# A change to a kernel

A Trainium2 kernel in Tile. Each change is traced through the code before it is run; then its result is given, and at the end why.

## The inputs

From the reference program:

~~~python
kernel_name = 'mk_adj_preln_d2_adj_512_3d8471'
def setup_inputs(seed: int = 0):
    np.random.seed(seed)
    _w = jnp.asarray
    def _rec_inputs():
        import jax
        import jax.numpy as jnp
        _gk = jax.random.key(seed)
        x = -0.0003929 + 0.9999 * jax.random.normal(jax.random.fold_in(_gk, 1), (64, 256, 512), jnp.float32)
        _a = jax.random.bernoulli(jax.random.fold_in(_gk, 2), 0.0625, (256, 256))
        _a = jnp.logical_or(_a, jnp.swapaxes(_a, -1, -2))
        _a = jnp.logical_or(_a, jnp.eye(256, dtype=bool))
        _af = _a.astype(jnp.float32)
        _af = _af * jax.random.uniform(jax.random.fold_in(_gk, 3), (256, 256), jnp.float32, 0.05, 1)
        adj = _af
        return x, adj
    x, adj = _rec_inputs()
    def _L0_gnn_setup():
        import jax, jax.numpy as jnp
        import numpy as np
        B, N, D, O = (8, 4096, 512, 512)
        key = jax.random.key(seed)
        k1, k2, k3, k4 = jax.random.split(key, 4)
        x = jax.random.normal(k1, (B, N, D), dtype=jnp.float32)
        adj = jax.random.uniform(k2, (N, N), dtype=jnp.float32)
        weight = jax.random.normal(k3, (D, O), dtype=jnp.float32) * 0.02
        bias = jax.random.normal(k4, (O,), dtype=jnp.float32) * 0.02
        return {'x': x, 'adj': adj, 'weight': weight, 'bias': bias}
    _L0_gnn_all = _L0_gnn_setup()
    _L0_gnn_in = {k: v for k, v in _L0_gnn_all.items() if k in ('weight', 'bias', )}
    del _L0_gnn_all
    def _L1_gnn_setup():
        import jax, jax.numpy as jnp
        import numpy as np
        B, N, D, H = (4, 2048, 512, 8)
        HD = D // H
        key = jax.random.key(seed)
        ks = jax.random.split(key, 10)
        x = jax.random.normal(ks[0], (B, N, D), dtype=jnp.float32)
        adj = (jax.random.uniform(ks[1], (N, N)) < 0.1).astype(jnp.float32)
        s = 1.0 / np.sqrt(D)
        Wq = jax.random.normal(ks[2], (D, D), dtype=jnp.float32) * s
        Wk = jax.random.normal(ks[3], (D, D), dtype=jnp.float32) * s
        Wv = jax.random.normal(ks[4], (D, D), dtype=jnp.float32) * s
        Wo = jax.random.normal(ks[5], (D, D), dtype=jnp.float32) * s
        bq = jnp.zeros((D,), jnp.float32)
        bk = jnp.zeros((D,), jnp.float32)
        bv = jnp.zeros((D,), jnp.float32)
        bo = jnp.zeros((D,), jnp.float32)
        return {'x': x, 'adj': adj, 'Wq': Wq, 'bq': bq, 'Wk': Wk, 'bk': bk, 'Wv': Wv, 'bv': bv, 'Wo': Wo, 'bo': bo}
    _L1_gnn_all = _L1_gnn_setup()
    _L1_gnn_in = {k: v for k, v in _L1_gnn_all.items() if k in ('Wq', 'bq', 'Wk', 'bk', 'Wv', 'bv', 'Wo', 'bo', )}
    del _L1_gnn_all
    return {
        "x": x,
        "adj": adj,
        "L0_gnn_weight": _L0_gnn_in["weight"],
        "L0_gnn_bias": _L0_gnn_in["bias"],
        "L1_gnn_Wq": _L1_gnn_in["Wq"],
        "L1_gnn_bq": _L1_gnn_in["bq"],
        "L1_gnn_Wk": _L1_gnn_in["Wk"],
        "L1_gnn_bk": _L1_gnn_in["bk"],
        "L1_gnn_Wv": _L1_gnn_in["Wv"],
        "L1_gnn_bv": _L1_gnn_in["bv"],
        "L1_gnn_Wo": _L1_gnn_in["Wo"],
        "L1_gnn_bo": _L1_gnn_in["bo"],
    }
~~~

## The kernel

This version passes the check below. Parts that the changes do not touch are left out, as marked.

~~~python
from contextlib import ExitStack
import concourse.bass as bass
import concourse.tile as tile
from concourse import mybir
from concourse.masks import make_identity
from concourse._compat import with_exitstack
F32 = mybir.dt.float32
I32 = mybir.dt.int32
AF = mybir.ActivationFunctionType
ALU = mybir.AluOpType
AX = mybir.AxisListType
P = 128
EPS = 1e-5
SCALE = 1.0 / 8.0
MASKED = -1000000000.0
BOUND = 1.0e22
def load_weight(nc, pool, w, name):
    t = pool.tile([P, w.shape[0] // P, w.shape[1]], F32, name=name)
    nc.sync.dma_start(t, w.rearrange("(c p) o -> p c o", p=P))
    return t
def load_row(queue, pool, b, name):
    t = pool.tile([P, b.shape[0]], F32, name=name)
    queue.dma_start(t, bass.AP(tensor=b.tensor, offset=b.offset, ap=[[0, P], [1, b.shape[0]]]))
    return t
def load_column(nc, pool, b, name):
    t = pool.tile([P, b.shape[0] // P], F32, name=name)
    nc.sync.dma_start(t, b.rearrange("(c p) -> p c", p=P))
    return t
def moments(nc, pool, mv, t, src, name):
    st = pool.tile([P, nc.vector.BN_STATS_DIM], F32, tag="st", name=f"st_{name}_{t}")
    nc.vector.bn_stats(st, src)
    nc.vector.bn_aggr(mv[:, t, :], st)
def norm_scales(nc, pool, mhalf, mv, name):
    n = mv.shape[1]
    rs = pool.tile([P, n], F32, tag="rs", name=f"rs_{name}")
    nb = pool.tile([P, n], F32, tag="nb", name=f"nb_{name}")
    nc.gpsimd.tensor_scalar(rs, mv[:, :, 1], EPS, None, op0=ALU.add)
    nc.gpsimd.tensor_tensor(rs, rs, mhalf[:, :n], op=ALU.pow)
    nc.gpsimd.tensor_scalar(nb, mv[:, :, 0], -1.0, None, op0=ALU.mult)
    nc.gpsimd.tensor_tensor(nb, nb, rs, op=ALU.mult)
    return rs, nb
def general_path(tc, x, adj, w0, b0, wq, bq, wk, bk, wv, bv, wo, bo, out):
    nc = tc.nc
    B, N, D = x.shape
    H, HD = 8, D // 8
    DC, NT, HP = D // P, N // P, H // 2
    with ExitStack() as ctx:
        const = ctx.enter_context(tc.tile_pool(name="g_const", bufs=1))
        act = ctx.enter_context(tc.tile_pool(name="g_act", bufs=1))
        att = ctx.enter_context(tc.tile_pool(name="g_att", bufs=2))
        small = ctx.enter_context(tc.tile_pool(name="g_small", bufs=2))
        psum = ctx.enter_context(tc.tile_pool(name="g_psum", bufs=1, space=bass.MemoryType.PSUM))
        adj_sb = const.tile([P, NT, N], F32, name="g_adj")
# ... lines 54 to 64 left out
        ident = const.tile([P, P], F32, name="g_ident")
        make_identity(nc, ident)
        mhalf = const.tile([P, NT], F32, name="g_mhalf")
        nc.vector.memset(mhalf, -0.5)
        adjT = const.tile([P, NT, N], F32, name="g_adjT")
        pa = psum.tile([P, NT, N], F32, tag="mm", name="g_pa", bufs=2)
# ... lines 71 to 74 left out
        mask = const.tile([P, NT, N], F32, name="g_mask")
# ... lines 76 to 78 left out
        def body(i):
            xt = act.tile([P, NT, D], F32, name="g_xt")
            nc.sync.dma_start(xt, x[bass.ds(i, 1)].rearrange("b (t p) d -> p (b t) d", p=P))
            mv = small.tile([P, NT, 2], F32, name="g_mv0")
# ... lines 83 to 85 left out
            h = act.tile([P, NT, D], F32, name="g_h")
            for t in range(NT):
                nc.scalar.activation(h[:, t, :], xt[:, t, :], AF.Relu, bias=nb[:, t:t + 1], scale=rs[:, t:t + 1])
            nc.gpsimd.tensor_tensor(xt, xt, b0_r[:, None, :].to_broadcast([P, NT, D]), op=ALU.add)
            yT = act.tile([P, DC, N], F32, name="g_yT")
            for d in range(DC):
                ps = psum.tile([P, N], F32, tag="mm", name=f"g_py{d}", bufs=2)
# ... lines 93 to 96 left out
            x1 = act.tile([P, NT, D], F32, name="g_x1")
            mv = small.tile([P, NT, 2], F32, name="g_mv1")
            for t in range(NT):
                ps = psum.tile([P, D], F32, tag="mm", name=f"g_pw{t}", bufs=2)
# ... lines 101 to 106 left out
            h1T = act.tile([P, DC, N], F32, name="g_h1T")
            for t in range(NT):
                h1 = act.tile([P, D], F32, name="g_h1")
                nc.scalar.activation(h1, x1[:, t, :], AF.Relu, bias=nb[:, t:t + 1], scale=rs[:, t:t + 1])
                ps = psum.tile([P, DC, P], F32, tag="mm", name=f"g_ph{t}", bufs=2)
                for d in range(DC):
                    nc.tensor.transpose(ps[:, d, :], h1[:, d * P:(d + 1) * P], ident)
                nc.vector.tensor_copy(h1T[:, :, t * P:(t + 1) * P], ps)
            nc.gpsimd.tensor_tensor(x1, x1, bo_r[:, None, :].to_broadcast([P, NT, D]), op=ALU.add)
            qk = []
            for w, bias, n in ((wq_sb, bq_c, "q"), (wk_sb, bk_c, "k")):
                o = act.tile([P, HP, N], F32, name=f"g_{n}T")
                for m in range(HP):
                    ps = psum.tile([P, N], F32, tag="mm", name=f"g_p{n}{m}", bufs=2)
# ... lines 121 to 125 left out
            v = act.tile([P, NT, D], F32, name="g_v")
            for t in range(NT):
                ps = psum.tile([P, D], F32, tag="mm", name=f"g_pv{t}", bufs=2)
# ... lines 129 to 132 left out
            oT = act.tile([P, HP, N], F32, name="g_oT")
            for hp in range(HP):
                ps = psum.tile([P, 2, NT * N], F32, tag="sc", name=f"g_sc{hp}")
# ... lines 136 to 140 left out
                a = att.tile([P, 2 * NT, N], F32, tag="a", name=f"g_a{hp}")
                nc.vector.scalar_tensor_tensor(a.rearrange("p (j t) m -> p j (t m)", j=2), ps, SCALE, mask_b,
                                               op0=ALU.mult, op1=ALU.add)
                nmax = small.tile([P, 2 * NT], F32, name="g_nmax")
                nc.vector.tensor_reduce(nmax, a, AX.X, ALU.max, negate=True)
                den = small.tile([P, 2 * NT], F32, name="g_den")
# ... lines 147 to 149 left out
                rden = small.tile([P, 2 * NT], F32, name="g_rden")
                nc.vector.reciprocal(rden, den)
                for i4 in range(2 * NT):
                    nc.gpsimd.tensor_scalar(a[:, i4, :], a[:, i4, :], rden[:, i4:i4 + 1], None, op0=ALU.mult)
                po = psum.tile([P, N], F32, tag="po", name=f"g_po{hp}")
                aT = att.tile([P, 2, NT, N], F32, tag="aT", name=f"g_aT{hp}")
                for j in range(2):
                    ps = psum.tile([P, NT, N], F32, tag="mm", name=f"g_tr{hp}{j}", bufs=2)
# ... lines 158 to 166 left out
            for t in range(NT):
                ps = psum.tile([P, D], F32, tag="mm", name=f"g_pp{t}", bufs=2)
# ... lines 169 to 192 left out
):
    nc = tc.nc
    B, N, D = x.shape
    H, HD = 8, D // 8
    DC = D // P
    NT = N // P
    GB = 2
    T = GB * NT
    GN = GB * N
    NG = B // GB
    HQ = 2
    HF = D // 2
    assert (N, D, HD, GN) == (256, 512, 64, 512)
    keep = ctx.enter_context(tc.tile_pool(name="keep", bufs=1))
    stats = keep.tile([P, 2, NG * HQ], F32, name="stats")
    flag = keep.tile([1, 1], I32, name="flag")
    main = ExitStack()
    const = main.enter_context(tc.tile_pool(name="const", bufs=1))
    dram = main.enter_context(tc.tile_pool(name="between", bufs=1, space=bass.MemoryType.DRAM))
    xpool = main.enter_context(tc.tile_pool(name="x", bufs=4))
    act = main.enter_context(tc.tile_pool(name="act", bufs=1))
    tmp = main.enter_context(tc.tile_pool(name="tmp", bufs=3))
    small = main.enter_context(tc.tile_pool(name="small", bufs=4))
    psum = main.enter_context(tc.tile_pool(name="psum", bufs=1, space=bass.MemoryType.PSUM))
    main.enter_context(tc.manual_schedule())
    free_banks, bank_of, whole = list(range(8)), {}, [False] * 8
    def bank(shape, name, seed=None):
        i = next(i for i in free_banks if seed is None or whole[i])
        free_banks.remove(i)
        t = psum.tile(shape, F32, tag=f"bank{i}", name=name)
        bank_of[id(t)] = (i, t)
        if seed is not None:
            nc.scalar.copy(t, seed[:, None, :].to_broadcast(shape))
        return t
    def give(t, all_written=True):
        i = bank_of.pop(id(t))[0]
        free_banks.append(i)
        whole[i] = all_written
    clock, later, entered = [0], [], [0]
    def after(delay, fn, *args):
        entered[0] += 1
        later.append((clock[0] + delay, entered[0], fn, args))
    def tick():
        clock[0] += 1
        due = sorted((e for e in later if e[0] <= clock[0]), key=lambda e: e[:2])
        later[:] = [e for e in later if e[0] > clock[0]]
        for _, _, fn, args in due:
            fn(*args)
    X, H0, Q, K, V, OT = {}, {}, {}, {}, {}, {}
    NI = P // 32
    def by_block(dram_k, i):
        return dram_k.rearrange("(i t b) d -> i b t d", i=NI, t=NT)[i]
    def blocks_of(xt, i, k):
        return xt[32 * i:32 * i + 32, k * NT:(k + 1) * NT, :]
    def load(g):
        X[g] = xpool.tile([P, T, D], F32, tag="x", name=f"x_{g}")
        for k in range(GB):
            for i in range(NI):
                nc.sync.dma_start(blocks_of(X[g], i, k), by_block(x[g * GB + k], i))
    def quarter(xt, i, k):
        return xt[:, k * NT:(k + 1) * NT, i * HF:(i + 1) * HF]
    X1 = [dram.tile([GB, N, D], F32, name=f"residual_{g}") for g in range(NG)]
    HT = [dram.tile([P, DC, NI, GB, N // NI], F32, name=f"hidden_{g}") for g in range(NG)]
    load(0)
    adj_r = tmp.tile([P, NT, N], F32, tag="u", name="adj_r")
# ... lines 258 to 261 left out
    ident = const.tile([P, P], F32, name="ident")
    make_identity(nc, ident)
    mhalf = const.tile([P, T], F32, name="mhalf")
    nc.vector.memset(mhalf, -0.5)
    ones = const.tile([P, HD], F32, name="ones")
    nc.vector.memset(ones, 1.0)
    adjT = const.tile([P, NT, N], F32, name="adjT")
    def turn_adjacency():
        adj_p = tmp.tile([P, NT, N], F32, tag="u", name="adj_p")
        for u in range(NT):
            nc.vector.tensor_copy(adj_p[:, u, :].rearrange("p (t i b) -> p i t b", i=NI, t=NT),
                                  adj_r[:, u, :].rearrange("p (i t b) -> p i t b", i=NI, t=NT))
        pa = bank([P, NT, N], "pa")
        for t in range(NT):
            for u in range(NT):
                nc.tensor.transpose(pa[:, t, u * P:(u + 1) * P],
                                    adj_p[:, u, t * P:(t + 1) * P], ident)
        nc.vector.tensor_copy(adjT, pa)
        give(pa, False)
    maskT = const.tile([P, NT, N], F32, name="maskT")
    maskT_f = maskT.rearrange("p k n -> p (k n)")
    top = const.tile([P, N], F32, name="top")
    top_b = top[:, None, :].to_broadcast([P, 2 * NT, N])
    def masks():
        adj_sb = tmp.tile([P, NT, N], F32, tag="u", name="adj_sb")
# ... lines 287 to 301 left out
        rowmax = small.tile([P, NT], F32, tag="rowmax", name="rowmax", bufs=1)
        nc.vector.tensor_reduce(rowmax, adj_sb, AX.X, ALU.max)
        spread = tmp.tile([P, NT, P], F32, tag="u", name="spread")
# ... lines 305 to 312 left out
    def load_layer1(n):
        w, bias = {"q": (wq, bq), "k": (wk, bk), "v": (wv, bv), "o": (wo, bo)}[n]
        if n in "qk":
            L1[n] = load_weight(nc, const, w, f"w{n}_sb"), load_column(nc, const, bias, f"b{n}_c")
        elif n == "v":
            L1[n] = load_weight(nc, const, w, "wv_sb"), None
        else:
            bv_c = const.tile([P, DC], F32, name="bv_c")
            wo_sb = const.tile([P, DC, D], F32, name="wo_sb")
# ... lines 322 to 328 left out
    def out_bias():
        wo_sb, bo_r, bv_c = L1["o"]
        bvb = tmp.tile([P, DC, P], F32, tag="u", name="bvb")
        nc.vector.tensor_copy(bvb, bv_c[:, :, None].to_broadcast([P, DC, P]))
        yield
        ps = bank([P, D], "pbo")
        for d in range(DC):
            nc.tensor.matmul(ps, bvb[:, d, :], wo_sb[:, d, :], start=(d == 0), stop=(d == DC - 1))
        nc.vector.tensor_tensor(bo_r, ps, bo_r, op=ALU.add)
        give(ps)
        split_bias(bo_r)
    W = {}
    def weight_sums(eng, w, n, spread=None):
        def part(i, j):
            return w[:, 2 * j:2 * j + 2, i * HF:(i + 1) * HF]
        s = {m: const.tile([P, 2, HF], F32, name=f"w{n}_{m}") for m in ("s1", "s2", "s4")}
        ops = ((s["s1"], part(1, 0), part(1, 1), ALU.add), (s["s2"], s["s1"], part(0, 0), ALU.subtract),
               (part(1, 0), part(0, 0), part(1, 0), ALU.subtract), (s["s4"], part(0, 1), s["s2"], ALU.subtract))
        for i, (o, p, q, op) in enumerate(ops):
            todo = lambda o=o, p=p, q=q, op=op: eng.tensor_tensor(o, p, q, op=op)
            if spread is None:
                todo()
            else:
                after(spread[i], todo)
        W[n] = dict(s, a11=part(0, 0), a12=part(0, 1), a22=part(1, 1), s3=part(1, 0))
    class Halves:
        def __init__(self, name, tokens, which):
            self.tokens = tokens
            self.t = {n: act.tile([P, 2, N], F32, tag=f"{n}{which}", name=f"{n}_{name}")
                      for n in ("t1", "t2", "t3", "t4")}
        def operand(self, n, c=slice(0, 2)):
            if n[0] == "t":
                return self.t[n][:, c, :]
            j, k = int(n[1]) - 1, int(n[2]) - 1
            return self.tokens[k][:, 2 * j:2 * j + 2, :][:, c, :]
        def sums(self, eng, which=("t1", "t2", "t3", "t4"), c=slice(0, 2)):
            args = {"t1": ("b12", "b11"), "t2": ("b22", "t1"), "t3": ("b22", "b12"), "t4": ("b21", "t2")}
            for n in which:
                p, q = args[n]
                eng.tensor_tensor(self.t[n][:, c, :], self.operand(p, c), self.operand(q, c), op=ALU.subtract)
    def product(ps, s, a, halves, b, by_token, start=True, stop=True):
        for m in range(2):
            for c in range(2):
                w, y = s[a][:, c, :], halves.operand(b, c)
                lhs, rhs = (y[:, m * P:(m + 1) * P], w) if by_token else (w[:, m * P:(m + 1) * P], y)
                nc.tensor.matmul(ps[:, m, :], lhs, rhs, start=(start and m + c == 0), stop=(c == 1),
                                 skip_group_check=True)
    def project(s, halves, by_token, name, place, first, done=None, seeds=()):
        def put(ps, i, k):
            first(place(i, k), ps, i)
        def more(ps, i, k):
            o = place(i, k)
            add(o, ps, o)
        def complete(i, k):
            if done:
                done(i, k)
        pa, pc = seeds or (bank([P, 2, N], f"{name}a"), None)
        product(pa, s, "a11", halves, "b11", by_token, start=not seeds, stop=False)
        put(pa, 0, 0)
# ... lines 388 to 393 left out
        yield
        product(pa, s, "s2", halves, "t2", by_token, start=False, stop=False)
        put(pa, 1, 0)
        yield
        pc = pc or bank([P, 2, N], f"{name}c")
        product(pc, s, "s3", halves, "t3", by_token, start=not seeds, stop=False)
        put(pc, 1, 1)
        yield
        product(pa, s, "s1", halves, "t1", by_token, start=False, stop=False)
        more(pa, 1, 1)
        complete(1, 1)
        yield
        product(pc, s, "a22", halves, "t4", by_token, start=False)
        more(pc, 1, 0)
        give(pc)
# ... lines 409 to 415 left out
    ONCE = {"a12": "b21", "a22": "t4", "s4": "b22"}
    FIRST2 = 2
    W2, spare = {}, []
    def block_sums(n):
        todo = []
        for a in ONCE:
            w = W[n][a]
            def part(i, j):
                return w[:, j, i * P:(i + 1) * P]
            s1, s2, s4 = (spare.pop(0) for _ in range(3))
            W2[n, a] = dict(a11=part(0, 0), a12=part(0, 1), a22=part(1, 1), s1=s1, s2=s2, s3=part(1, 0), s4=s4)
            for o, p, q, op in ((s1, part(1, 0), part(1, 1), ALU.add), (s2, s1, part(0, 0), ALU.subtract),
                                (part(1, 0), part(0, 0), part(1, 0), ALU.subtract), (s4, part(0, 1), s2, ALU.subtract)):
                todo.append((nc.gpsimd.tensor_tensor, o, p, q, op))
        return todo
    class Blocks:
        def __init__(self, x, t):
            self.x, self.t = x, t
        def operand(self, n):
            if n[0] == "t":
                return self.t[..., {"t1": 0, "t3": 1, "t2": 2, "t4": 3}[n], :]
            return self.x[..., int(n[1]) - 1, int(n[2]) - 1, :]
        def sums(self, eng):
            t, op = self.t, ALU.subtract
            eng.tensor_tensor(t[..., 0:2, :], self.x[..., :, 1, :], self.x[..., 0, :, :], op=op)
            eng.tensor_tensor(t[..., 2, :], self.operand("b22"), t[..., 0, :], op=op)
            eng.tensor_tensor(t[..., 3, :], self.operand("b21"), t[..., 2, :], op=op)
    def project2(n, halves, blocks, by_token, name, place, first, done=None, seeds=(), add_up=False):
        s = W[n]
        def part(t, i, k):
            m, h = (k, i) if by_token else (i, k)
            t = t if m is None else t[:, m:m + 1, :]
            return t.rearrange("p m (h j) -> p (m h) j", j=P) if h is None else t[:, :, h * P:(h + 1) * P]
        class Inner:
            def __init__(self, a, i, k, own, shared):
                self.w, self.x, self.own, self.shared = W2[n, a], blocks[ONCE[a]], own, shared
                self.sum, self.r = shared[:, 0:1, :], shared[:, 1:2, :]
                self.o = place(i, k)
            def mm(self, o, a, b, start=False):
                lhs, rhs = self.w[a], self.x.operand(b)
                if by_token:
                    lhs, rhs = rhs, lhs
                nc.tensor.matmul(o[:, 0, :], lhs, rhs, start=start, stop=True, skip_group_check=True)
            def begin(self, src, i, k):
                first(part(self.o, i, k), src, 0, None if by_token else i)
            def add(self, src, i, k):
                o = part(self.o, i, k)
                add(o, src if src.shape[1] == o.shape[1] else src.to_broadcast([P, o.shape[1], P]), o)
            def u1(self):
                self.mm(self.sum, "a11", "b11", True)
            def only(self, *quarters, fresh=False):
                for q in quarters:
                    a, b = {(0, 0): ("a12", "b21"), (0, 1): ("s4", "b22"), (1, 0): ("a22", "t4")}[q]
                    self.mm(part(self.own, *q), a, b, fresh)
                    fresh = False
            def u2(self):
                self.mm(self.sum, "s2", "t2")
            def s3t3(self):
                self.mm(self.r, "s3", "t3")
            def u3(self):
                self.mm(self.sum, "s1", "t1")
        def put(ps, i, k):
            first(place(i, k), ps, i)
        def more(ps, i, k):
            o = place(i, k)
            add(o, ps, o)
        def complete(i, k):
            if done:
                done(i, k)
        pa, pc = seeds or (bank([P, 2, N], f"{name}a"), None)
        product(pa, s, "a11", halves, "b11", by_token, start=not seeds, stop=False)
        put(pa, 0, 0)
        yield
        pc = pc or bank([P, 2, N], f"{name}c")
        product(pc, s, "s3", halves, "t3", by_token, start=not seeds, stop=False)
        put(pc, 1, 1)
        yield
        product(pa, s, "s2", halves, "t2", by_token, start=False, stop=False)
        put(pa, 1, 0)
        yield
# ... lines 496 to 500 left out
        for p in inner:
            if p is not p3 or add_up:
                p.add(p.sum, 0, 0)
            else:
# ... lines 505 to 511 left out
        yield
        product(pa, s, "s1", halves, "t1", by_token, start=False, stop=False)
        more(pa, 1, 1)
        complete(1, 1)
        yield
        for p in inner:
            p.u2()
            p.s3t3()
            if p is not p3 or add_up:
                p.add(p.sum, 1, 0)
                p.add(p.r, 1, None)
# ... lines 523 to 544 left out
    def add(o, ps, u):
        nc.vector.tensor_tensor(o, ps, u, op=ALU.add)
    def add_to(o, ps, i):
        add(o, ps, o)
    def split_bias(row):
        nc.vector.tensor_tensor(row[:, HF:], row[:, HF:], row[:, :HF], op=ALU.subtract)
    def seeded(row, name):
        return tuple(bank([P, 2, N], f"{name}{b}", seed=row[:, h * HF:(h + 1) * HF]) for h, b in enumerate("ac"))
    def ready(g, moments_at, scales_at, relus_at, batches=1):
        xt = X[g]
        mv = small.tile([P, T, 2], F32, tag="mv", name=f"mv0_{g}")
        n = T // batches
        h = []
        def scales(i):
            h.append(norm_scales(nc, small, mhalf, mv[:, i * n:(i + 1) * n, :], f"0_{g}_{i}"))
            if i == 0:
                H0[g] = act.tile([P, T, D], F32, tag="h", name=f"h_{g}", bufs=2)
        def relu(t):
            rs, nb = h[t // n]
            nc.scalar.activation(H0[g][:, t, :], xt[:, t, :], AF.Relu,
                                 bias=nb[:, t % n:t % n + 1], scale=rs[:, t % n:t % n + 1])
        for t in range(T):
            after(moments_at[t], moments, nc, small, mv, t, xt[:, t, :], f"0_{g}")
            if (t + 1) % n == 0:
                after(scales_at[t // n], scales, t // n)
            after(relus_at[t], relu, t)
    Y, YH, HS, AT = {}, {}, {}, {}
    def begin_y(g):
        yT = Y[g] = act.tile([P, DC, GN], F32, tag=f"yT{g % 2}", name=f"yT_{g}")
        YH[g] = Halves(f"y_{g}", [yT[:, :, k * N:(k + 1) * N] for k in range(GB)], (g + 1) % 2)
        return yT
    def first_adjacency():
        yT, h = begin_y(0), H0.pop(0)
        pss = {}
        def part(d, b):
            if d not in pss:
                pss[d] = bank([P, GN], f"py_{d}")
            for k in range(NT):
                nc.tensor.matmul(pss[d][:, b * N:(b + 1) * N], h[:, b * NT + k, d * P:(d + 1) * P],
                                 adjT[:, k, :], start=(b + k == 0), stop=(k == NT - 1), skip_group_check=True)
        for d in range(DC):
            part(d, 0)
        for d in range(DC):
# ... lines 588 to 590 left out
            give(ps)
            YH[0].sums(nc.gpsimd, ("t1",) if d < 2 else ("t2",), d % 2)
            if d == 3:
                YH[0].sums(nc.gpsimd, ("t3", "t4"))
            yield
    def adjacency_sums():
        def block(j, k):
            return adjT[:, j - 1, (k - 1) * P:k * P]
        t = act.tile([P, 4, P], F32, tag="t24o", name="adjT_t")
        AT.update(b11=block(1, 1), b21=block(2, 1), b22=block(2, 2), t1=t[:, 0, :], t2=t[:, 1, :], t3=t[:, 2, :],
                  t4=t[:, 3, :])
        for o, p, q in (("t1", block(1, 2), block(1, 1)), ("t2", block(2, 2), AT["t1"]),
                        ("t3", block(2, 2), block(1, 2)), ("t4", block(2, 1), AT["t2"])):
            nc.gpsimd.tensor_tensor(AT[o], p, q, op=ALU.subtract)
    def feature_sums(g):
        def block(i, j):
            return H0[g].rearrange("p (b j) d -> p b j d", b=GB)[:, :, j - 1, (i - 1) * HF:i * HF]
        s12 = act.tile([P, 2, GB, HF], F32, tag="t2", name=f"hs12_{g}")
        s4 = act.tile([P, GB, HF], F32, tag="t24", name=f"hs4_{g}")
        HS[g] = dict(a11=block(1, 1), a12=block(1, 2), a22=block(2, 2), s1=s12[:, 0], s2=s12[:, 1], s3=block(2, 1), s4=s4)
        for o, p, q, op in ((s12[:, 0], block(2, 1), block(2, 2), ALU.add), (s12[:, 1], s12[:, 0], block(1, 1), ALU.subtract),
                            (block(2, 1), block(1, 1), block(2, 1), ALU.subtract)):
            nc.gpsimd.tensor_tensor(o, p, q, op=op)
    def last_feature_sum(g):
        nc.gpsimd.tensor_tensor(HS[g]["s4"], HS[g]["a12"], HS[g]["s2"], op=ALU.subtract)
    def adjacency(g):
        yT = begin_y(g)
        H0.pop(g)
        def place(i, k):
            return yT[:, 2 * i:2 * i + 2, :].rearrange("p c (b k n) -> p c b k n", b=GB, k=NT)[:, :, :, k, :]
        def product(ps, a, b, start=True):
            for c in range(2):
                for m in range(GB):
                    nc.tensor.matmul(ps[:, c, m, :], HS[g][a][:, m, c * P:(c + 1) * P], AT[b],
                                     start=(start and c + m == 0), stop=True, skip_group_check=True)
        def new(n):
            return bank([P, 2, GB, P], f"py_{g}{n}")
        def more(ps, i, k):
            o = place(i, k)
            add(o, ps, o)
        pa = new("a")
        product(pa, "a11", "b11")
        nc.scalar.copy(place(0, 0), pa)
        yield
        pc = new("c")
        product(pc, "s3", "t3")
        nc.scalar.copy(place(1, 1), pc)
        yield
        product(pa, "s2", "t2", False)
        nc.scalar.copy(place(1, 0), pa)
        yield
        pb = new("b")
        product(pb, "a12", "b21")
        more(pb, 0, 0)
        give(pb)
        yield
        product(pa, "s1", "t1", False)
        more(pa, 1, 1)
        yield
        product(pc, "a22", "t4", False)
        more(pc, 1, 0)
        give(pc)
        yield
        product(pa, "s4", "b22", False)
        nc.scalar.copy(place(0, 1), pa)
        give(pa)
        after(1, YH[g].sums, nc.gpsimd, ("t1", "t2"))
        after(3, YH[g].sums, nc.gpsimd, ("t3", "t4"))
        yield
    def layer0(g, seeds):
        xt, halves = X.pop(g), YH.pop(g)
        mv = small.tile([P, T, 2], F32, tag="mv", name=f"mv1_{g}")
        h1 = act.tile([P, T, D], F32, tag="h1", name=f"h1_{g}")
        r = act.tile([P, DC * NI, GB, NT, 32], F32, tag="r", name=f"r_{g}")
        done = []
        def relu(k, rs, nb):
            for t in range(NT):
                nc.scalar.activation(h1[:, k * NT + t, :], xt[:, k * NT + t, :], AF.Relu,
                                     bias=nb[:, t:t + 1], scale=rs[:, t:t + 1])
        def turn(k):
            for t in range(NT):
                nc.vector.transpose(r[:, :, k, t, :], h1[:, k * NT + t, :].rearrange("p (j b) -> p j b", b=32))
        def leave_residual(k):
            for i in range(NI):
                nc.sync.dma_start(by_block(X1[g][k], i), blocks_of(xt, i, k))
        def leave_hidden():
            dst = HT[g].rearrange("(j f) d i k n -> i f d j (k n)", f=32)
            for i in range(NI):
                nc.sync.dma_start(dst[i], r[32 * i:32 * i + 32].rearrange("p (d j) k t b -> p d j (k t b)", j=NI))
        def finished(i, k):
            done.append(k)
            if done.count(k) == 2:
                s = slice(k * NT, (k + 1) * NT)
                for t in range(k * NT, (k + 1) * NT):
                    moments(nc, small, mv, t, xt[:, t, :], f"1_{g}")
                rs, nb = norm_scales(nc, small, mhalf, mv[:, s, :], f"1_{g}_{k}")
                wait = 3
                after(wait, relu, k, rs, nb)
                after(1 if len(done) < 4 else 2, leave_residual, k)
                after(wait + 1, turn, k)
                if len(done) == 4:
                    after(wait + 2, leave_hidden)
        yield from project(W["0"], halves, True, f"w_{g}", lambda i, k: quarter(xt, i, k), add_to, finished, seeds)
    H1T, HH, HO = {}, {}, {}
    def load_hidden(g):
        H1T[g] = xpool.tile([P, GB, DC, N], F32, tag="x", name=f"h1T_{g}")
        for k in range(GB):
            nc.sync.dma_start(H1T[g][:, k].rearrange("p d n -> p (d n)").rearrange("p (i n) -> p i n", n=N // NI),
                              HT[g][:, :, :, k, :].rearrange("p d i n -> p (d i) n"))
    def load_residual(g):
        X[g] = xpool.tile([P, T, D], F32, tag="x", name=f"x1_{g}")
        nc.sync.dma_start(X[g], X1[g].rearrange("k (t p) d -> p (k t) d", p=P))
    def hidden_sums(g, *steps):
        HH[g] = Halves(f"h_{g}", [H1T[g][:, k] for k in range(GB)], 0 if g else 1)
        for step, n in zip(steps, ("t3", "t1", "t2", "t4")):
            after(step, HH[g].sums, nc.gpsimd, (n,))
    H2, O2 = {}, {}
    def block_hidden(g, step):
        t = act.tile([P, GB, 4, P], F32, tag="t2", name=f"t2_{g}")
        t4 = act.tile([P, 4, P], F32, tag="t24", name=f"t24_{g}")
        x = H1T[g][:, :, 2:4, :].rearrange("p k c (n j) -> p k c n j", j=P)
        H2[g] = block_sums_of(x, t, HH[g], t4, nc.gpsimd, step)
    def block_outputs(g, eng, step):
        x = OT[g][:, 2:4, :].rearrange("p c (k n j) -> p k c n j", k=GB, j=P)
        if g < NG - 1:
            t4 = act.tile([P, 4, P], F32, tag="t24o", name=f"t24o_{g}")
            t = AS["rest"][:, 2:4, :].rearrange("p k (q j) -> p k q j", j=P)
        else:
            t4 = act.tile([P, 4, P], F32, tag="t24", name=f"t24o_{g}")
            t = act.tile([P, GB, 4, P], F32, tag="t2", name=f"t2o_{g}")
        O2[g] = block_sums_of(x, t, HO[g], t4, eng, step)
    def block_sums_of(x, t, halves, t4, eng, step):
        both = Blocks(x, t)
        last = Blocks(halves.t["t4"].rearrange("p c (n j) -> p c n j", j=P), t4)
        after(step, both.sums, eng)
        after(step + 1, last.sums, eng)
        return {"b21": Blocks(x[:, 0], t[:, 0]), "b22": Blocks(x[:, 1], t[:, 1]), "t4": last}
    def queries_keys(g):
        for n, store in (("q", Q), ("k", K)):
            store[g] = {}
            bias = L1[n][1]
            def first(o, ps, i, m=None):
                for c in range(2) if m is None else (m,):
                    to, src = (o[:, c, :], ps[:, c, :]) if m is None else (o, ps)
                    nc.scalar.activation(to, src, AF.Identity, bias=bias[:, 2 * i + c:2 * i + c + 1])
            def place(i, k):
                if (i, k) not in store[g]:
                    store[g][i, k] = act.tile([P, 2, N], F32, tag=f"{n}{i}{k}", name=f"{n}_{g}_{i}{k}")
                return store[g][i, k]
            if g < FIRST2:
                yield from project(W[n], HH[g], False, f"{n}_{g}", place, first)
            else:
                yield from project2(n, HH[g], H2[g], False, f"{n}_{g}", place, first)
    def values(g):
        v = act.tile([P, HQ, GB, NT, HF], F32, tag="yT0", name=f"v_{g}")
        V[g] = {(i, k): v[:, i, k] for i in range(HQ) for k in range(GB)}
        def first(o, ps, i, m=None):
            nc.scalar.copy(o, ps)
        def place(i, k):
            return V[g][i, k]
        if g < FIRST2:
            yield from project(W["v"], HH.pop(g), True, f"v_{g}", place, first)
        else:
            yield from project2("v", HH.pop(g), H2.pop(g), True, f"v_{g}", place, first)
    def quarter_of(batch, i):
        return batch.rearrange("(t p) d -> p t d", p=P)[:, :, i * HF:(i + 1) * HF]
    def seed_outputs(g):
        return seeded(L1["o"][1], f"o_{g}")
    def post(g, seeds):
        xt = X.pop(g)
        halves = HO.pop(g)
        def place(i, k):
            return quarter(xt, i, k)
        complete = []
        def done(i, k):
            complete.append(k)
            if g == NG - 1:
                nc.sync.dma_start(quarter_of(out[g * GB + k], i), quarter(xt, i, k))
            elif complete.count(k) == 2:
                nc.sync.dma_start(out[g * GB + k].rearrange("(t p) d -> p t d", p=P), xt[:, k * NT:(k + 1) * NT, :])
        if g < FIRST2:
            yield from project(W["o"], halves, True, f"o_{g}", place, add_to, done, seeds)
        else:
            yield from project2("o", halves, O2.pop(g), True, f"o_{g}", place, add_to, done, seeds, add_up=True)
    A, AS = {}, {}
    def score(g, qd, sum_delay):
        pair = [act.tile([P, GB, 2 * NT, N], F32, tag="h", name=f"a_{g}_{qd}_{c}", bufs=2) for c in range(2)]
        for c in range(2):
            for b in range(GB):
                ps = [bank([P, NT * N], f"sc_{g}_{qd}_{c}{b}_{j}") for j in range(2)]
                q, k = Q[g][qd, b], K[g][qd, b]
                for kt in range(NT):
                    for j in range(2):
                        nc.tensor.matmul(ps[j][:, kt * N:(kt + 1) * N],
                                         k[j * HD:(j + 1) * HD, c, kt * P:(kt + 1) * P],
                                         q[j * HD:(j + 1) * HD, c, :], start=(kt == 0), stop=True,
                                         skip_group_check=True)
                a = A[c, b] = pair[c][:, b]
                for j in range(2):
                    nc.vector.scalar_tensor_tensor(a[:, j * NT:(j + 1) * NT, :].rearrange("p k n -> p (k n)"),
                                                   ps[j], SCALE, maskT_f, op0=ALU.mult, op1=ALU.add)
                    give(ps[j])
                if g == NG - 1 and c + b == 2:
                    after(2, lambda a: nc.vector.tensor_tensor(a, a, top_b, op=ALU.subtract), a)
                else:
                    nc.gpsimd.tensor_tensor(a, a, top_b, op=ALU.subtract)
                after((3, 4, 5, 8 if sum_delay > 3 else 6)[2 * c + b], exponent, a)
                after(sum_delay + 2 * c + b, key_sum, g, qd, c, b)
    def exponent(a):
        nc.scalar.activation(a, a, AF.Exp)
    def key_sum(g, qd, c, b):
        if c + b == 0:
            AS["all"] = act.tile([P, 2, GB, 2, N], F32, tag="h1", name=f"as_{g}_{qd}")
        AS[c, b] = AS["all"][:, c, b]
        a4 = A[c, b].rearrange("p (j k) n -> p j k n", j=2)
        nc.gpsimd.tensor_tensor(AS[c, b], a4[:, :, 0, :], a4[:, :, 1, :], op=ALU.add)
    def attend(g, qd):
        pd = bank([P, GN], f"pden_{g}_{qd}")
        po = [bank([P, GN], f"pav_{g}_{qd}_{f}") for f in range(2)]
        for b in range(GB):
            for h in range(4):
                nc.tensor.matmul(pd[h * 32:(h + 1) * 32, b * N:(b + 1) * N], ones[:, 0:32], AS[h // 2, b][:, h % 2, :],
                                 start=(b == 0), stop=True, tile_position=(0, h * 32), skip_group_check=True)
        for b in range(GB):
            v = V[g][qd, b]
            for k in range(NT):
                for f in range(2):
                    for h in range(4):
                        nc.tensor.matmul(po[f][h * 32:(h + 1) * 32, b * N:(b + 1) * N],
                                         v[:, k, h * HD + f * 32:h * HD + f * 32 + 32],
                                         A[h // 2, b][:, (h % 2) * NT + k, :],
                                         start=(b + k == 0), stop=(k == NT - 1), tile_position=(0, h * 32),
                                         skip_group_check=True)
        i = g * HQ + qd
        if i == 0:
            AS["rest"] = act.tile([P, 4, GN], F32, tag="yT1", name="rest")
        den, rden = AS["rest"][:, 0, :], AS["rest"][:, 1, :]
        nc.scalar.activation(den, pd, AF.Identity, accum_out=stats[:, 0, i:i + 1])
        give(pd)
        def invert(c):
            nc.vector.reciprocal(rden[:, c * P:(c + 1) * P], den[:, c * P:(c + 1) * P])
        early = 2 if g >= FIRST2 and (g, qd) != (NG - 1, 1) else 4
        for c in range(early):
            invert(c)
        if qd == 0:
            last = g == NG - 1
            OT[g] = (xpool if last else act).tile([P, DC, GN], F32, tag="x" if last else "r", name=f"oT_{g}")
            HO[g] = Halves(f"o_{g}", [OT[g][:, :, k * N:(k + 1) * N] for k in range(GB)], 0 if last else 1)
        def note():
            nc.scalar.activation(den, rden, AF.Identity, accum_out=stats[:, 1, i:i + 1])
        def divide():
            for c in range(early, 4):
                invert(c)
            for f in range(2):
                nc.vector.tensor_tensor(OT[g][:, 2 * qd + f, :], po[f], rden, op=ALU.mult)
                give(po[f])
            after(2 if (g, qd) == (NG - 1, 1) else 3, note)
            wait = 7 if (g, qd) == (NG - 2, 1) else 0
            sums = lambda: HO[g].sums(nc.gpsimd, ("t3", "t2", "t4") if qd else ("t1",))
            if wait:
                after(wait, sums)
            else:
                sums()
            if qd and g >= FIRST2:
                block_outputs(g, nc.gpsimd, wait + 1 if g >= NG - 2 else 2)
        after(1, divide)
    def run(gen, steps=99):
        for _ in zip(range(steps), gen):
            tick()
    side = [[] for _ in range(NG)]
    mask_steps, bias_steps = masks(), out_bias()
    STEPS = 7
    for i, n in enumerate("qkvo"):
        side[2 + 2 * i].append((load_layer1, n))
        side[4 + 4 * i].append((lambda n: weight_sums(nc.gpsimd, L1[n][0], n, [2 + STEPS * j for j in range(4)]), n))
    for i in range(2):
        side[13 + i].append((lambda: next(bias_steps, None),))
    for i in range(7):
        side[20 + i].append((lambda: next(mask_steps, None),))
    ready(0, (0, 0, 2, 2), (0, 2), (1, 1, 3, 3), batches=2)
    load(1)
    ready(1, (4, 4, 4, 4), (4,), (5, 5, 6, 6))
    after(6, feature_sums, 1)
    after(7, last_feature_sum, 1)
    tick()
    turn_adjacency()
    adjacency_sums()
    split_bias(b0_r)
    tick()
    weight_sums(nc.vector, w0_sb, "0", (0, 0, 6, 7))
    load(2)
    tick()
    tick()
    steps = first_adjacency()
    run(steps, 3)
    seeds = seeded(b0_r, "w_0")
    run(steps)
    for g in range(NG - 1):
        for fn, *args in side[g]:
            fn(*args)
        if g + 2 < NG:
            ready(g + 2, (1, 1, 1, 1), (1,), (3, 3, 3, 3))
            after(4, feature_sums, g + 2)
            after(5, last_feature_sum, g + 2)
        weighted, turned = layer0(g, seeds), adjacency(g + 1)
        for i, n in enumerate((0, 0, 0, 1, 1, 2, 3) if g == 0 else (1, 1, 2, 2, 1, 0, 0)):
            next(weighted)
            for _ in range(n):
                next(turned)
            if i == 5:
                seeds = seeded(b0_r, f"w_{g + 1}")
            tick()
            if i == 2 and g + 3 < NG:
                load(g + 3)
        for rest in (weighted, turned):
            for _ in rest:
                pass
        if g == NG - 3:
            load_hidden(0)
    load_hidden(1)
    hidden_sums(0, 1, 1, 2, 2)
    steps = layer0(NG - 1, seeds)
    run(steps, 4)
    run(queries_keys(0))
    score(0, 0, 6)
    tick()
    run(steps)
    hidden_sums(1, 1, 2, 6, 7)
    run(values(0))
    for g in range(NG):
        attend(g, 0)
        load_residual(g)
        if g + 2 < NG:
            load_hidden(g + 2)
        score(g, 1, 5 if g < NG - 1 else 3)
        tick()
        if g == 0:
            for n, tag in ((4 * DC, "w0_sb"), (4, "w0_s1"), (4, "w0_s2"), (4, "w0_s4"), (4, "adjT"), (4, "b0_r")):
                t = const.tile([P, n, P], F32, tag=tag, name=f"spare_{tag}")
                spare.extend(t[:, i, :] for i in range(n))
        for n, at in (("q", 7),) if g == 0 else (("k", 1), ("v", 5)) if g == 1 else (("o", 2),) if g == 2 else ():
            for i, work in enumerate(block_sums(n)):
                after(at + i // 3, *work)
        if g + 1 < NG:
            run(queries_keys(g + 1))
        else:
            last = post(g - 1, seed_outputs(g - 1))
            run(last, 6)
        attend(g, 1)
        if g + 1 < NG:
            score(g + 1, 0, 5)
            tick()
            steps = values(g + 1)
            run(steps, 5)
            seeds = seed_outputs(g) if g + 2 < NG else None
            run(steps)
            if g + 2 < NG:
                hidden_sums(g + 2, 2, 3, 4, 5)
                if g + 2 >= FIRST2:
                    block_hidden(g + 2, 6)
                run(post(g, seeds))
    run(last)
    last = post(NG - 1, seed_outputs(NG - 1))
    run(last, 2)
    bad = tmp.tile([P, 2 * NG * HQ], F32, tag="u", name="bad")
    worst = small.tile([P, 1], F32, tag="worst", name="worst", bufs=1)
    nc.vector.tensor_scalar(bad, stats.rearrange("p s i -> p (s i)"), BOUND, None, op0=ALU.is_gt)
    nc.vector.tensor_reduce(worst, bad, AX.X, ALU.max)
    pf = bank([1, 1], "pf")
    nc.tensor.matmul(pf, worst, ones[:, 0:1], start=True, stop=True)
    nc.vector.tensor_copy(flag, pf)
    give(pf, False)
    run(last)
    main.close()
    again = nc.values_load(flag[0:1, 0:1], min_val=0, max_val=P)
    with tc.If(again > 0):
        general_path(tc, x, adj, w0, b0, wq, bq, wk, bk, wv, bv, wo, bo, out)
_INS = ['x', 'adj', 'L0_gnn_weight', 'L0_gnn_bias', 'L1_gnn_Wq', 'L1_gnn_bq', 'L1_gnn_Wk', 'L1_gnn_bk',
        'L1_gnn_Wv', 'L1_gnn_bv', 'L1_gnn_Wo', 'L1_gnn_bo']
_OUTS = [((64, 256, 512), 'float32')]
def kernel(**inputs):
    import numpy as _np
    import concourse.bacc as _bacc
    import concourse.tile as _tile
    from concourse import mybir as _mybir
    from concourse.bass_utils import run_bass_kernel_spmd as _run
    nc = _bacc.Bacc("TRN2", target_bir_lowering=False, num_devices=1)
    arrays, args = {}, []
    for name in _INS:
        a = _np.ascontiguousarray(inputs[name])
        arrays[f"in_{name}_dram"] = a
        args.append(nc.dram_tensor(f"in_{name}_dram", a.shape, _mybir.dt.from_np(a.dtype), kind="ExternalInput").ap())
    for i, (shape, dtype) in enumerate(_OUTS):
        dt = _mybir.dt.from_np(_np.dtype(dtype))
        args.append(nc.dram_tensor(f"out_{i}_dram", shape, dt, kind="ExternalOutput").ap())
    with _tile.TileContext(nc) as tc:
        kernel_body(tc, *args)
    r = _run(nc, [arrays], core_ids=[0])
    got = tuple(r.results[0][f"out_{i}_dram"] for i in range(len(_OUTS)))
    return got[0]
~~~

## The check

Each version is built for the chip and then run in the instruction-level simulator with its race detector on. The run must end, and the outputs must be finite and agree with the reference within bounds. A version can fail by a data race, a semaphore race, a deadlock, NaN or inf, wrong values, a read of memory that it has not written, or a refusal by the build. The simulator fills memory that was never written with NaN and refuses most reads of bytes that still belong to an earlier tile. Tile gives a tile its slot at its first write; tiles of one tag take their slots in the order in which the code first writes them, while other ready work may be reordered; a deadlock over slots is found when the kernel is built.

## Change 1, to the kernel above

~~~diff
--- before.py
+++ after.py
@@ -773,7 +773,7 @@
         else:
             yield from project2("o", halves, O2.pop(g), True, f"o_{g}", place, add_to, done, seeds, add_up=True)
     A, AS = {}, {}
-    def score(g, qd, sum_delay):
+    def score(g, qd, sum_delay, exps=(3, 4, 5, 8)):
         pair = [act.tile([P, GB, 2 * NT, N], F32, tag="h", name=f"a_{g}_{qd}_{c}", bufs=2) for c in range(2)]
         for c in range(2):
             for b in range(GB):
@@ -790,11 +790,11 @@
                     nc.vector.scalar_tensor_tensor(a[:, j * NT:(j + 1) * NT, :].rearrange("p k n -> p (k n)"),
                                                    ps[j], SCALE, maskT_f, op0=ALU.mult, op1=ALU.add)
                     give(ps[j])
-                if g == NG - 1 and c + b == 2:
+                if (g == NG - 1 or (g, qd) == (0, 0)) and c + b == 2:
                     after(2, lambda a: nc.vector.tensor_tensor(a, a, top_b, op=ALU.subtract), a)
                 else:
                     nc.gpsimd.tensor_tensor(a, a, top_b, op=ALU.subtract)
-                after((3, 4, 5, 8 if sum_delay > 3 else 6)[2 * c + b], exponent, a)
+                after(exps[2 * c + b], exponent, a)
                 after(sum_delay + 2 * c + b, key_sum, g, qd, c, b)
     def exponent(a):
         nc.scalar.activation(a, a, AF.Exp)
@@ -845,12 +845,19 @@
                 nc.vector.tensor_tensor(OT[g][:, 2 * qd + f, :], po[f], rden, op=ALU.mult)
                 give(po[f])
             after(2 if (g, qd) == (NG - 1, 1) else 3, note)
-            wait = 7 if (g, qd) == (NG - 2, 1) else 0
-            sums = lambda: HO[g].sums(nc.gpsimd, ("t3", "t2", "t4") if qd else ("t1",))
-            if wait:
-                after(wait, sums)
+            wait = 0
+            if qd == 0:
+                HO[g].sums(nc.gpsimd, ("t1",))
+            elif g < NG - 2:
+                HO[g].sums(nc.gpsimd, ("t3", "t2", "t4"))
+            elif g == NG - 2:
+                wait = 8
+                after(7, HO[g].sums, nc.gpsimd, ("t3",))
+                after(8, HO[g].sums, nc.vector, ("t2",))
+                after(8, HO[g].sums, nc.gpsimd, ("t4",))
             else:
-                sums()
+                HO[g].sums(nc.vector, ("t3", "t2"))
+                HO[g].sums(nc.gpsimd, ("t4",))
             if qd and g >= FIRST2:
                 block_outputs(g, nc.gpsimd, wait + 1 if g >= NG - 2 else 2)
         after(1, divide)
@@ -869,12 +876,12 @@
         side[20 + i].append((lambda: next(mask_steps, None),))
     ready(0, (0, 0, 2, 2), (0, 2), (1, 1, 3, 3), batches=2)
     load(1)
-    ready(1, (4, 4, 4, 4), (4,), (5, 5, 6, 6))
-    after(6, feature_sums, 1)
-    after(7, last_feature_sum, 1)
+    ready(1, (4, 4, 4, 4), (4,), (8, 8, 8, 8))
+    after(4, adjacency_sums)
+    after(8, feature_sums, 1)
+    after(8, last_feature_sum, 1)
     tick()
     turn_adjacency()
-    adjacency_sums()
     split_bias(b0_r)
     tick()
     weight_sums(nc.vector, w0_sb, "0", (0, 0, 6, 7))
@@ -890,10 +897,10 @@
             fn(*args)
         if g + 2 < NG:
             ready(g + 2, (1, 1, 1, 1), (1,), (3, 3, 3, 3))
-            after(4, feature_sums, g + 2)
-            after(5, last_feature_sum, g + 2)
+            after(4 if g else 5, feature_sums, g + 2)
+            after(5 if g else 6, last_feature_sum, g + 2)
         weighted, turned = layer0(g, seeds), adjacency(g + 1)
-        for i, n in enumerate((0, 0, 0, 1, 1, 2, 3) if g == 0 else (1, 1, 2, 2, 1, 0, 0)):
+        for i, n in enumerate((0, 0, 1, 2, 2, 2, 0) if g == 0 else (1, 1, 2, 2, 1, 0, 0)):
             next(weighted)
             for _ in range(n):
                 next(turned)
@@ -911,18 +918,20 @@
     hidden_sums(0, 1, 1, 2, 2)
     steps = layer0(NG - 1, seeds)
     run(steps, 4)
-    run(queries_keys(0))
-    score(0, 0, 6)
+    both = queries_keys(0)
+    run(both, 7)
+    run(steps)
+    run(both)
+    score(0, 0, 4, (3, 4, 5, 6))
     tick()
-    run(steps)
-    hidden_sums(1, 1, 2, 6, 7)
+    hidden_sums(1, 6, 6, 7, 7)
     run(values(0))
     for g in range(NG):
         attend(g, 0)
         load_residual(g)
         if g + 2 < NG:
             load_hidden(g + 2)
-        score(g, 1, 5 if g < NG - 1 else 3)
+        score(g, 1, *((5,) if g < NG - 1 else (3, (3, 4, 5, 6))))
         tick()
         if g == 0:
             for n, tag in ((4 * DC, "w0_sb"), (4, "w0_s1"), (4, "w0_s2"), (4, "w0_s4"), (4, "adjT"), (4, "b0_r")):
@@ -956,6 +965,7 @@
     worst = small.tile([P, 1], F32, tag="worst", name="worst", bufs=1)
     nc.vector.tensor_scalar(bad, stats.rearrange("p s i -> p (s i)"), BOUND, None, op0=ALU.is_gt)
     nc.vector.tensor_reduce(worst, bad, AX.X, ALU.max)
+    run(last, 3)
     pf = bank([1, 1], "pf")
     nc.tensor.matmul(pf, worst, ones[:, 0:1], start=True, stop=True)
     nc.vector.tensor_copy(flag, pf)
~~~

### Trace

1. The hunks, in order.
 - `score` gains `exps`. The default (3, 4, 5, 8) replaces the `sum_delay` choice.
 - The `c + b == 2` subtract of (0, 0) moves from `nc.gpsimd` to `nc.vector`, delayed by 2.
 - `divide`: the last sums of g=30 and g=31 are split over GpSimd and VectorE, and `wait` becomes 8 (tags `t21..t41`, `t20..t40`, `t24o`).
 - Start: `adjacency_sums` moves to delay 4; the relus and feature sums of g=1 move to 8 (tags `t24o`, `h`, `t2`, `t24`).
 - Loop: feature sums for g=0 come one tick later, and the interleave becomes (0,0,1,2,2,2,0).
 - `queries_keys(0)` runs around the rest of `layer0(31)`; `score(0,0,4,...)` and `hidden_sums(1,6,6,7,7)` are retimed.
 - `score(31,1)` passes its delays explicitly.
 - `run(last, 3)` goes before bank `pf`.

2. Start of the kernel. Is AT filled before use, and H0[1] before its sums? The ticks after `ready` give clocks 1, 2, 3, 4. `turn_adjacency` is emitted at clock 1, so adjT is written before `adjacency_sums` at clock 4. `run(steps, 3)` gives 5, 6, 7. The fourth yield of `first_adjacency` gives 8. At clock 8 the entries of g=1 run by `e[:2]`: four relus, then `feature_sums`, then `last_feature_sum`, in entry order. H0[1] was allocated by `scales` at clock 4. The in-place write of `block(2, 1)` therefore follows the relus. AT is first read in `adjacency(1)`, after clock 8. The longer-lived `rs_0_1_0` meets only `rs_0_2_0` at clock 9, with four buffers. Writers precede readers throughout.

3. Loop g=0, from clock 8. The counts still add to 7, the number of yields in `adjacency`. Trip 2 takes a11; trip 3 takes s3 and s2; trip 4 takes a12 and s1; trip 5 takes a22 and s4. Could `feature_sums(2)` claim the single `t2` slot before s1 is read? It is due at 8+5=13, the tick ending trip 4, just after the s1 product. `last_feature_sum(2)`, the first writer of the new `t24`, is due at 14, after the s4 product of trip 5. No slot cycle arises. For g=1 the fifth `next` is in trip 3 and the sums come at that trip's tick, as the unchanged delay 4 gives.

4. Seeds at trip 5. `seeded` needs two free banks whose `whole` is set. Before the loop the pool holds 5, 6, 7, 0, 3, 4, with 3 and 4 given whole. `adjacency` has by then returned its pa, pb and pc, each [P,2,GB,P], 512 columns all written. The Trainium skill's PSUM page says a matmul without `first_mm` adds only where the bit is set; these banks were covered by matmul writes, so the seed survives. The `YH[1]` sums come at 14 and 16; further ticks and readers belong to the next iteration, whose first tick is 16. Does `layer0(1)` read t3 before that? Trip 6 ends at clock 15. The next iteration's first `next(weighted)` is emitted at 15, and tick 16 follows. Its first printed product uses b11, its later ones t2 then t3; lines 388 to 393 are left out. The old interleave put these sums at 15 and 17, one tick later, so the margin only grows.

5. `queries_keys(0)` around `layer0(31)`. `zip(range(7), gen)` stops without drawing an eighth item, so the generator is resumable, and `bias` and `first` stay bound to q until it resumes. The loop's seven `next(weighted)` fit seven steps per `project`; part of that body is left out. Each paused product holds at most a few of eight banks. `HH[0]` sums came within the first two of four ticks. The second `run(both)` gives ticks for relu at 3, turn at 4 and `leave_hidden` at 5 after `finished`, so `h1_31` and `r_31` are emitted before their slots pass to `AS["all"]` and `OT[0]`. h_0 uses `t11..t41` while y_31 uses `t10..t40`, so these do not clash.

6. `score(0,0,4,(3,4,5,6))`, at clock C. The vector subtract is due at C+2, its exponent at C+6, its key sum at C+7. The other key sums are at 4, 5, 6 against exponents at 3, 4, 5. One tick plus seven of `values(0)` reaches C+8, before `attend(0,0)`. `hidden_sums(1,...)` set at C+1 gives t3, t1 at C+7 and t2, t4 at C+8, so t1 precedes t2 and t2 precedes t4. They take the `t10..t40` slots after y_31's products are emitted, and `queries_keys(1)` comes later. Both inputs of the vector subtract start at partition 0, and it is a plain SBUF operation.

7. `score(31,1)` has key sums at 3, 4, 5, 6 and exponents at the same ticks. Which runs first? `exponent` is entered before `key_sum`, so the sort puts it first. Delay 6 equals the old value there.

8. `divide` for g=30, attended at clock C, divided at C+1. t3 is due C+8; t2 then t4 at C+9; blocks at C+10 and C+11. After the tick of `score(31,0)`, five and two steps of `values(31)` reach C+8, and the tick of `score(31,1)` reaches C+9. `post(30)` then reads b11, ticks to C+10, reads t3, ticks to C+11, reads t2. The inner blocks come with its fourth step, after C+11. `O2[30]` is set at once in `block_outputs`, before its pop. VectorE writes t2 and GpSimd reads it for t4; Tile's semaphore orders that. For g=31, t1 was made at qd 0, t3 and t2 precede t4, and block sums follow one tick later as before.

9. `run(last, 3)` before `pf`. Could `project2` hold all eight banks after five steps? Lines 496 to 500 are left out. The existing loop, however, stops `values(g+1)` with `run(steps, 5)` and then calls `seed_outputs`, taking two more banks at that same point of `project2`. `post` holds its two seeds where `values` holds pa and pc, so one bank for `pf` is to be had. `attend` has returned its banks through `divide`. `bad` keeps its place after the statistics' writes.

10. Weighing. Every retimed writer is emitted ahead of its reader, with slot reuse in tag order. The riskiest new access is the `post(30)` read of the block sums, closed by `block_outputs(g, nc.gpsimd, wait + 1 ...)` landing at C+10 and C+11. The `pf` bank rests on partly unprinted lines, but the five-step stop of `values` supports it. The forecast is that the version passes.

Verdict before the run: it passes the check (chance of passing: 88 in 100).

### Result

The version passed the check. It also gave the right result on a Trainium2 chip.

## Why change 1 passed

A near version deadlocked:

~~~text
DeadlockException: Deadlock detected!
Tile h1_31_5711 (needed by I-5967, InstActivation from kernel.py::668) is waiting for a slot of tag 'h1' of pool 'act' (bufs=1); all of that tag's slots are held by as_0_0_5957.
If the tiles on a line above must be live at the same time, raise bufs= for their tag or give some of them another tag.
  line 994, in kernel: with _tile.TileContext(nc) as tc:
~~~

From that version to this one:

~~~diff
--- before.py
+++ after.py
@@ -685,5 +685,5 @@
                     moments(nc, small, mv, t, xt[:, t, :], f"1_{g}")
                 rs, nb = norm_scales(nc, small, mhalf, mv[:, s, :], f"1_{g}_{k}")
-                wait = 3 if g < NG - 1 else 6
+                wait = 3
                 after(wait, relu, k, rs, nb)
                 after(1 if len(done) < 4 else 2, leave_residual, k)
@@ -791,5 +791,5 @@
                                                    ps[j], SCALE, maskT_f, op0=ALU.mult, op1=ALU.add)
                     give(ps[j])
-                if g == NG - 1 and c + b == 2:
+                if (g == NG - 1 or (g, qd) == (0, 0)) and c + b == 2:
                     after(2, lambda a: nc.vector.tensor_tensor(a, a, top_b, op=ALU.subtract), a)
                 else:
@@ -919,9 +919,11 @@
     steps = layer0(NG - 1, seeds)
     run(steps, 4)
-    run(queries_keys(0))
-    score(0, 0, 7, (4, 5, 7, 9))
+    both = queries_keys(0)
+    run(both, 7)
+    run(steps)
+    run(both)
+    score(0, 0, 4, (3, 4, 5, 6))
     tick()
-    run(steps)
-    hidden_sums(1, 1, 2, 6, 7)
+    hidden_sums(1, 6, 6, 7, 7)
     run(values(0))
     for g in range(NG):
~~~

The easiest place to break is the single `h1` slot in pool `act`: `h1_31` must be first written, read and released before `as_0_0` takes it.

The rule comes from the code and the settled Tile behaviour: a slot goes to the tile whose first write is emitted first. `h1_31` is first written by `relu`, `as_0_0` by `key_sum`.

In this version `run(steps)` stands between `run(both, 7)` and `run(both)`, before `score`. With `wait = 3`, the last relu is due at most five ticks after `run(steps)` begins, and the turn one tick later. The remaining seven key steps then pass, and `key_sum` comes only four ticks after `score`.

In the near version `score(0, 0, 7, (4, 5, 7, 9))` preceded `run(steps)`. With `score` at clock C, the remaining layer steps began at C+1, so a relu with wait 6 was due no earlier than C+7. The first `key_sum` was due at C+7 and had been entered earlier, so it ran first even on a tie. The message names that pair: `h1_31_5711` waits, `as_0_0_5957` holds. The rest of the cycle is likely ScalarE: the last exponent, due at C+9, which `attend(0, 0)` needs before it finishes with `as_0_0`, is queued behind the blocked activation.

The earlier passing kernel had the old order but wait 3 and delay 6.

The trace in hindsight. The forecast was right. Step 5 decided it: "so `h1_31` and `r_31` are emitted before their slots pass to `AS["all"]` and `OT[0]`", which is the handoff the near version lost. Step 10 ranked the `post(30)` read as riskiest; the near run points to the `h1` handoff instead. Steps 5, 8 and 9 rested partly on left-out lines of `project` and `project2`; the pass shows that the build finds no slot cycle and that a bank for `pf` was free. The chip result is right too.

To carry over. When steps of interleaved generators or their tick delays move, compute for each single-buffer tag the tick of every tile's first write, including the order of entry on a tie, and check that no write or read of the tile that holds the slot is, through its inputs or its engine's queue, behind an instruction that waits for that slot.
